# Deeper buffering of the source sweep: rings of four for marks, one-hot tiles and messages, and five PSUM banks for the gathers

A Trainium2 kernel in raw Bass, reviewed for correctness before it was run.

## The reference

~~~python
import numpy as np
import jax
import jax.numpy as jnp
def _softmax(x, axis=-1):
    return jax.nn.softmax(x, axis=axis)
def _gelu(x):
    return jax.nn.gelu(x, approximate=True)
def _silu(x):
    return jax.nn.silu(x)
def _sigmoid(x):
    return jax.nn.sigmoid(x)
def _layernorm(x, axis=-1, eps=1e-05):
    m = jnp.mean(x, axis=axis, keepdims=True)
    v = jnp.var(x, axis=axis, keepdims=True)
    return (x - m) / jnp.sqrt(v + eps)
def _scatter_add(tgt, idx, src, axis=0):
    return tgt.at[idx].add(src)
def _segment_sum(src, seg, n):
    return jax.ops.segment_sum(src, seg, n)
kernel_name = 'mk_gnn_resnorm_d4_gnn_r8_49c298'
def setup_inputs(seed: int=0):
    np.random.seed(seed)
    _w = jnp.asarray
    def _rec_inputs():
        import jax
        import jax.numpy as jnp
        _gk = jax.random.key(seed)
        x = -0.0005121 + 1.001 * jax.random.normal(jax.random.fold_in(_gk, 1), (12500, 32), jnp.float32)
        _s = jax.random.randint(jax.random.fold_in(_gk, 2), (200000,), 0, 12500, jnp.int32)
        _d = jax.random.randint(jax.random.fold_in(_gk, 3), (200000,), 0, 12500, jnp.int32)
        _loop = jnp.arange(12500, dtype=jnp.int32)
        src = jnp.concatenate([_s, _d, _loop])
        dst = jnp.concatenate([_d, _s, _loop])
        _o = jnp.argsort(dst, stable=True)
        src = src[_o]
        dst = dst[_o]
        edge_attr_32 = -8.16379e-05 + 0.999858 * jax.random.normal(jax.random.fold_in(_gk, 12), (412500, 32), jnp.float32)
        edge_weight = jax.random.uniform(jax.random.fold_in(_gk, 14), (412500,), jnp.float32, 0.0, 1)
        return (x, src, dst, edge_attr_32, edge_weight)
    x, src, dst, edge_attr_32, edge_weight = _rec_inputs()
    def _L0_gnn_setup():
        import jax, jax.numpy as jnp
        import numpy as np
        N_NODES = 12500
        N_EDGES = 200000
        D_FEAT = 32
        key = jax.random.key(seed)
        k1, k2, k3 = jax.random.split(key, 3)
        features = jax.random.normal(k1, (N_NODES, D_FEAT), dtype=jnp.float32)
        src = jax.random.randint(k2, (N_EDGES,), 0, N_NODES, dtype=jnp.int64)
        dst = jax.random.randint(k3, (N_EDGES,), 0, N_NODES, dtype=jnp.int64)
        return {'features': features, 'src': src, 'dst': dst}
    _L0_gnn_all = _L0_gnn_setup()
    _L0_gnn_in = {k: v for k, v in _L0_gnn_all.items() if k in ()}
    del _L0_gnn_all
    def _L1_gnn_setup():
        import jax, jax.numpy as jnp
        import numpy as np
        N_NODES = 12500
        N_EDGES = 400000
        D = 32
        N_LAYERS = 5
        def _gine_layer(x, edge_attr, src, dst, eps_l, W1_l, b1_l, W2_l, b2_l, n_nodes):
            msg = jax.nn.relu(x[src] + edge_attr)
            agg = jax.ops.segment_sum(msg, dst, num_segments=n_nodes)
            h = (1.0 + eps_l) * x + agg
            h = jax.nn.relu(h @ W1_l.T + b1_l)
            return h @ W2_l.T + b2_l
        key = jax.random.key(seed)
        ks = jax.random.split(key, 8)
        x = jax.random.normal(ks[0], (N_NODES, D), dtype=jnp.float32)
        edge_attr = jax.random.normal(ks[1], (N_EDGES, D), dtype=jnp.float32)
        edge_index = jax.random.randint(ks[2], (2, N_EDGES), 0, N_NODES, dtype=jnp.int64)
        eps = jnp.zeros((N_LAYERS,), dtype=jnp.float32)
        scale = 1.0 / np.sqrt(D)
        W1 = jax.random.normal(ks[3], (N_LAYERS, D, D), dtype=jnp.float32) * scale
        b1 = jax.random.normal(ks[4], (N_LAYERS, D), dtype=jnp.float32) * scale
        W2 = jax.random.normal(ks[5], (N_LAYERS, D, D), dtype=jnp.float32) * scale
        b2 = jax.random.normal(ks[6], (N_LAYERS, D), dtype=jnp.float32) * scale
        return {'x': x, 'edge_attr': edge_attr, 'eps': eps, 'W1': W1, 'b1': b1, 'W2': W2, 'b2': b2, 'edge_index': edge_index}
    _L1_gnn_all = _L1_gnn_setup()
    _L1_gnn_in = {k: v for k, v in _L1_gnn_all.items() if k in ('eps', 'W1', 'b1', 'W2', 'b2')}
    del _L1_gnn_all
    def _L2_gnn_setup():
        import jax, jax.numpy as jnp
        import numpy as np
        N_NODES = 12500
        N_EDGES = 200000
        F_IN = 32
        F_OUT = 32
        key = jax.random.key(seed)
        kx, kr, kc, kv, kw = jax.random.split(key, 5)
        x = jax.random.normal(kx, (N_NODES, F_IN), dtype=jnp.float32)
        rows = jnp.sort(jax.random.randint(kr, (N_EDGES,), 0, N_NODES, dtype=jnp.int64))
        cols = jax.random.randint(kc, (N_EDGES,), 0, N_NODES, dtype=jnp.int64)
        vals = jax.random.uniform(kv, (N_EDGES,), dtype=jnp.float32)
        weight = jax.random.normal(kw, (F_IN, F_OUT), dtype=jnp.float32) / np.sqrt(F_IN)
        return {'x': x, 'rows': rows, 'cols': cols, 'vals': vals, 'weight': weight}
    _L2_gnn_all = _L2_gnn_setup()
    _L2_gnn_in = {k: v for k, v in _L2_gnn_all.items() if k in ('weight',)}
    del _L2_gnn_all
    def _L3_gnn_setup():
        import jax, jax.numpy as jnp
        import numpy as np
        N_NODES = 12500
        N_EDGES = 250000
        C = 32
        key = jax.random.key(seed)
        k1, k2, k3, k4 = jax.random.split(key, 4)
        x = jax.random.normal(k1, (N_NODES, C), dtype=jnp.float32)
        edge_index = jax.random.randint(k2, (2, N_EDGES), 0, N_NODES, dtype=jnp.int64)
        initrange = 0.1
        w_src = jax.random.uniform(k3, (C,), dtype=jnp.float32, minval=-initrange, maxval=initrange)
        w_tgt = jax.random.uniform(k4, (C,), dtype=jnp.float32, minval=-initrange, maxval=initrange)
        gate_bias = jnp.zeros((1,), dtype=jnp.float32)
        return {'x': x, 'edge_index': edge_index, 'w_src': w_src, 'w_tgt': w_tgt, 'gate_bias': gate_bias}
    _L3_gnn_all = _L3_gnn_setup()
    _L3_gnn_in = {k: v for k, v in _L3_gnn_all.items() if k in ('w_src', 'w_tgt', 'gate_bias')}
    del _L3_gnn_all
    return {'x': x, 'src': src, 'dst': dst, 'edge_attr_32': edge_attr_32, 'edge_weight': edge_weight, 'L1_gnn_eps': _L1_gnn_in['eps'], 'L1_gnn_W1': _L1_gnn_in['W1'], 'L1_gnn_b1': _L1_gnn_in['b1'], 'L1_gnn_W2': _L1_gnn_in['W2'], 'L1_gnn_b2': _L1_gnn_in['b2'], 'L2_gnn_weight': _L2_gnn_in['weight'], 'L3_gnn_w_src': _L3_gnn_in['w_src'], 'L3_gnn_w_tgt': _L3_gnn_in['w_tgt'], 'L3_gnn_gate_bias': _L3_gnn_in['gate_bias']}
def reference(x, src, dst, edge_attr_32, edge_weight, L1_gnn_eps, L1_gnn_W1, L1_gnn_b1, L1_gnn_W2, L1_gnn_b2, L2_gnn_weight, L3_gnn_w_src, L3_gnn_w_tgt, L3_gnn_gate_bias):
    import jax
    import jax.numpy as jnp
    def _L0_gnn_ref(features, src, dst):
        import jax, jax.numpy as jnp
        import numpy as np
        N_NODES = 12500
        N_EDGES = 200000
        D_FEAT = 32
        messages = features[src]
        h = jax.ops.segment_sum(messages, dst, num_segments=N_NODES)
        return h
    def _L1_gnn_ref(x, edge_attr, eps, W1, b1, W2, b2, edge_index):
        import jax, jax.numpy as jnp
        import numpy as np
        N_NODES = 12500
        N_EDGES = 400000
        D = 32
        N_LAYERS = 5
        def _gine_layer(x, edge_attr, src, dst, eps_l, W1_l, b1_l, W2_l, b2_l, n_nodes):
            msg = jax.nn.relu(x[src] + edge_attr)
            agg = jax.ops.segment_sum(msg, dst, num_segments=n_nodes)
            h = (1.0 + eps_l) * x + agg
            h = jax.nn.relu(h @ W1_l.T + b1_l)
            return h @ W2_l.T + b2_l
        src = edge_index[0]
        dst = edge_index[1]
        n_nodes = x.shape[0]
        out = x
        for l in range(N_LAYERS):
            out = jax.nn.relu(_gine_layer(x, edge_attr, src, dst, eps[l], W1[l], b1[l], W2[l], b2[l], n_nodes))
        return out
    def _L2_gnn_ref(x, rows, cols, vals, weight):
        import jax, jax.numpy as jnp
        import numpy as np
        N_NODES = 12500
        N_EDGES = 200000
        F_IN = 32
        F_OUT = 32
        gathered = x[cols] * vals[:, None]
        z = jax.ops.segment_sum(gathered, rows, num_segments=x.shape[0])
        return z @ weight
    def _L3_gnn_ref(x, edge_index, w_src, w_tgt, gate_bias):
        import jax, jax.numpy as jnp
        import numpy as np
        N_NODES = 12500
        N_EDGES = 250000
        C = 32
        N = x.shape[0]
        src = edge_index[0]
        dst = edge_index[1]
        ones = jnp.ones(src.shape[0], dtype=x.dtype)
        deg = jax.ops.segment_sum(ones, src, num_segments=N)
        deg_inv_sqrt = jnp.where(deg > 0, deg ** (-0.5), 0.0)
        norm = deg_inv_sqrt[src] * deg_inv_sqrt[dst]
        x_j = x[src]
        x_i = x[dst]
        gate = jax.nn.sigmoid(x_j @ w_src + x_i @ w_tgt + gate_bias[0])
        msg = (norm * gate)[:, None] * x_j
        out = jax.ops.segment_sum(msg, dst, num_segments=N)
        return out
    edge_index = jnp.stack([src, dst])
    x = _layernorm(x + _L0_gnn_ref(x, src, dst), axis=-1)
    x = _layernorm(x + _L1_gnn_ref(x, edge_attr_32, L1_gnn_eps, L1_gnn_W1, L1_gnn_b1, L1_gnn_W2, L1_gnn_b2, edge_index), axis=-1)
    x = _layernorm(x + _L2_gnn_ref(x, src, dst, edge_weight, L2_gnn_weight), axis=-1)
    x = _layernorm(x + _L3_gnn_ref(x, edge_index, L3_gnn_w_src, L3_gnn_w_tgt, L3_gnn_gate_bias), axis=-1)
    return x
_drawn_inputs = setup_inputs
def setup_inputs(seed=0):
    import zlib
    import numpy as np
    out = dict(_drawn_inputs(seed))
    spreads = {'L1_gnn_eps': (0.0, 0.8)}
    factors = {'L1_gnn_b1': 8.0, 'L1_gnn_b2': 2.786, 'L3_gnn_w_src': 8.0, 'L3_gnn_w_tgt': 8.0}
    for name, (base, spread) in spreads.items():
        noise = np.random.default_rng([zlib.crc32(name.encode()), seed]).standard_normal(out[name].shape)
        drawn = base * np.exp(spread * noise) if base else spread * noise
        out[name] = jnp.asarray(drawn.astype(out[name].dtype))
    for name, factor in factors.items():
        out[name] = (out[name] * factor).astype(out[name].dtype)
    return out
~~~

## The kernel before

This version passed the check below.

Parts that the change does not touch are left out, as marked.

~~~python
from contextlib import ExitStack
import concourse.bass as bass
from concourse import mybir
F32 = mybir.dt.float32
BF16 = mybir.dt.bfloat16
F8 = mybir.dt.float8e4
I32 = mybir.dt.int32
I16 = mybir.dt.int16
ALU = mybir.AluOpType
ACT = mybir.ActivationFunctionType
X = mybir.AxisListType.X
P = 128
D = 32
G = 62
EC = P * G
HB = 98
NP = HB * P
BG = 14
BPC = HB // BG
SBG = 10
SBPC = -(-HB // SBG)
ROWS = P * HB
WIDE = 3 * 32 + 1
REC = D + 1
WIN = 256
YA = D + 1
BANK = 512
EPS = 1e-5
TILE = 125
QUAD = 4
FILLS = 16
LANES = 8
SPANS = ((0, 16), (16, 32), (32, 48), (48, 62))
BATCH = 8
WHOLE = (P - 1) // 16 * 16
RING = 4
FOUND = 5
LEAD = 3
class Chunk:
    def __init__(self, turn, slot):
        self.turn, self.slot = turn, slot
        self.number = 2 * turn + slot
class Block:
    layout = (BPC, BG)
    def __init__(self, turn, place):
        self.turn, self.place = turn, place
        self.per_chunk, self.n = self.layout
        self.per_turn = 2 * self.per_chunk
        self.number = self.per_turn * turn + place
        self.chunk = 2 * turn + place // self.per_chunk
        self.par = place // self.per_chunk
        self.b = place % self.per_chunk
        self.slot = place % 2
        self.third = self.number % 3
        self.h0 = self.n * self.b
        self.n = min(self.n, HB - self.h0)
        self.hs = slice(self.h0, self.h0 + self.n)
        self.across = slice(self.h0 * P, (self.h0 + self.n) * P)
    def ahead(self, k):
        past, place = divmod(self.place + k, self.per_turn)
        return type(self)(self.turn + past, place)
class PassBlock(Block):
    def __init__(self, b, chunk, count):
        self.b, self.chunk, self.count = b, chunk, count
        self.number = count * b + chunk
        self.h0 = BG * b
class SourceBlock(Block):
    layout = (SBPC, SBG)
def build_program(nc, x, src, dst, edge_attr, edge_weight, eps, w1, b1, w2, b2, w_lin, w_src, w_tgt,
                  gate_bias, out):
    N = x.shape[0]
    E = src.shape[0]
    L = eps.shape[0]
    NCH = -(-E // EC)
    TURNS = NCH // 2
    BLOCKS = NCH * BPC
    SBLOCKS = NCH * SBPC
    FULL = (NCH - 1) * EC
    LAST_P = (E - FULL) // G
    LAST_G = (E - FULL) % G
    NT = NP + 2 * P
    QUADS = E // (QUAD * TILE)
    TILES = QUAD * QUADS
    REST = N - (P - 1) * HB
    assert NCH % 2 == 0 and x.shape[1] == D and 0 < REST <= HB
    assert 96 <= LAST_P < P - 1 and LAST_G > 0 and E % (QUAD * TILE) == 0
    slot_dram = [nc.dram_tensor(f"slot_table{c}", (ROWS + EC, REC), F32, kind="Internal").ap() for c in range(NCH)]
    row_dram = nc.dram_tensor("row_table", (NCH, 2, HB, P), BF16, kind="Internal").ap()
    near_dram = nc.dram_tensor("source_marks", (NCH, P, HB * P // 2), BF16, kind="Internal").ap()
    far_dram = nc.dram_tensor("target_marks", (NCH, BPC, P, BG * P), BF16, kind="Internal").ap()
    w_dram = nc.dram_tensor("slot_weight", (NCH, P, HB), F32, kind="Internal").ap()
    x2p_dram = nc.dram_tensor("x2_parts", (NT, 3 * D), BF16, kind="Internal").ap()
    bp_dram = nc.dram_tensor("target_parts", (NT, 4), BF16, kind="Internal").ap()
    t_dram = nc.dram_tensor("node_table", (NT, D), F32, kind="Internal").ap()
    y_dram = nc.dram_tensor("gated_table", (NT, D + 2), F32, kind="Internal").ap()
    z_dram = nc.dram_tensor("sum_table", (NT, REC), F32, kind="Internal").ap()
    with ExitStack() as ctx:
        def sb(name, shape, dt=F32, scope=ctx):
            return scope.enter_context(nc.sbuf_tensor(name, shape, dt))
        def sem(name):
            return ctx.enter_context(nc.semaphore(name))
        banks = ctx.enter_context(nc.psum_tensor("banks", [P, 8, BANK], F32))
# ... lines 103 to 157 left out
        mid = ExitStack()
        lo_bc = sb("lo_bc", [P, HB * P], BF16, mid)
        rec_in = sb("rec_in", [P, BPC, BG, REC], F32, mid)
        parts = sb("parts", [P, HB, 3, D], BF16, mid)
        agg = sb("agg", [P, NT], F32, mid)
        hot_t = sb("hot_t", [P, 2, BG * P], BF16, mid)
        hot_d = sb("hot_d", [P, 2, BG // 2, WIN, 2], BF16, mid)
        msg = sb("msg", [P, 2, BG, 3 * D], BF16, mid)
        msg_more = sb("msg_more", [P, 2, BG * 3 * D], F32, mid)
        w_col = sb("w_col", [P, 2, HB], F32, mid)
        near_now = msg_more[:, 0, :].bitcast(BF16)[:, 0:SBG * P].rearrange("p (s m) -> p s m", s=2)
        near1 = lo_bc[:, 0:HB * P // 2]
        more = lo_bc[:, HB * P // 2:HB * P]
        in_groups = lambda words: words.rearrange("p (g q) -> p g q", g=BG)
        halved = lambda words: words.bitcast(BF16).rearrange("p (g q t) -> p g q t", g=BG, t=2)[:, :, :, 1]
        msg_words = [msg[:, :, :, :].rearrange("p s g q -> p (s g q)").bitcast(F32),
                     more[:, 2 * BG * P:2 * BG * P + 6 * BG * D].bitcast(F32),
                     msg_more[:, 0, :], msg_more[:, 1, :]]
        msg1 = [in_groups(words) for words in msg_words]
        top1 = [halved(words) for words in msg_words]
        by_window = lambda words: words.rearrange("p (a n t) -> p a n t", n=WIN, t=2)
        hot_d1 = [hot_d[:, 0], hot_d[:, 1], by_window(hot_t[:, :, :].rearrange("p s m -> p (s m)")),
                  by_window(more[:, 0:2 * BG * P])]
        mid.close()
        early.close()
        late = ExitStack()
# ... lines 184 to 191 left out
        target_sums = agg3[:, 5 * BG * P:5 * BG * P + HB * REC].rearrange("p (h f) -> p h f", f=REC)
        hot_d3 = sb("hot_d3", [P, 2, BG // 2, WIN, 2], BF16, late)
        hot_s = [hot_d3[:, r % 2, :, r // 2 * P:r // 2 * P + P, :] for r in range(4)]
        msg3 = sb("msg3", [P, 4, BG, 3 * D + 1], F32, late)
# ... lines 196 to 372 left out
        def _(sp):
# ... lines 374 to 485 left out
            def load_window(blk):
                if blk.number >= RING:
                    wait_alone(sp, gathered[2], blk.number - RING + 3)
                base = window_base(sp, blk.chunk + 1)
                sp.dma_start(x_win[:, blk.number % RING, :, :], x2p_dram[bass.ds(base, WIN), :].rearrange(
# ... lines 491 to 496 left out
            def fast():
# ... lines 498 to 523 left out
                for slot in (0, 1):
                    sp.wait_ge(near_out[slot], 16 + 16 * (SBLOCKS // 2))
                    sp.wait_ge(far_out[slot], 16 + 16 * (BLOCKS // 2))
                load_chunk(0, 0)
# ... lines 528 to 530 left out
                for blk, more in sweep(sp):
                    if blk.b == 1 and more >= BPC - 1:
                        sp.wait_ge(taken[3], blk.number)
                        load_chunk(blk.chunk + 1, 1 - blk.par)
                    if more >= BPC:
                        wait_alone(sp, gathered[3], blk.number + 3)
                        load_near(blk.ahead(BPC))
                        load_far(blk.ahead(BPC))
# ... lines 539 to 580 left out
        def _(pool):
# ... lines 582 to 602 left out
            def scatter_chunk(c, loads):
# ... lines 604 to 612 left out
                for g in range(G):
# ... lines 614 to 618 left out
                    pool.indirect_dma_start(
                        out=slot_dram[c.number], out_offset=bass.IndirectOffsetOnAxis(ap=idx_now[:, c.slot, g:g + 1], axis=0),
                        in_=recs[:, c.slot, g, :], in_offset=None).then_inc(scattered[lane], 16)
                wait_run(c, G)
            for number in range(NCH):
                scatter_chunk(Chunk(number // 2, number % 2), 4 if number == NCH - 1 else len(SPANS) + 1)
            wait_scattered(pool, NCH)
            def make_last(q, at, ring):
                for n in range(BLOCKS):
                    pool.wait_ge(rest_made[q], n + 1)
                    pool.tensor_tensor(msg3[:, n % ring, :, at + D:at + 2 * D], msg3[:, n % ring, :, at:at + D],
                                       top3[:, n % ring, :, at:at + D], ALU.subtract).then_inc(msg_made[q], 1)
            def fast():
                make_last(2, D + 1, RING)
# ... lines 633 to 637 left out
            def general():
# ... lines 639 to 642 left out
                for layer in range(4):
# ... lines 644 to 649 left out
                    with pool.Fori(0, QUADS) as t:
                        wait_alone(pool, ends_in[layer], 32 * t + 32)
                        for j in range(QUAD):
# ... lines 653 to 663 left out
                            pool.indirect_dma_start(
                                out=z_dram, out_offset=bass.IndirectOffsetOnAxis(ap=gen.target, axis=0),
                                in_=gen.totals, in_offset=None, compute_op=ALU.add).then_inc(tile_out[half][j], 16)
                            wait_alone(pool, tile_out[half][j], 16 * t + (past + 16))
                        pool.sem_inc(quads_done, 1)
# ... lines 669 to 673 left out
        def _(dve):
# ... lines 675 to 785 left out
            def nodes(layer, sums, fast):
# ... lines 787 to 855 left out
                if layer == 2:
# ... lines 857 to 865 left out
                    dve.drain()
                    v.tensor_scalar(room.b, room.b, room.bias, None, ALU.add)
                    dve.drain()
                    if fast:
                        v.tensor_copy(room.b_left, room.b)
                        v.memset(room.b_parts, 0.0)
                        dve.drain()
                        split(lambda q: parts3[:, :, q, 0:D], room.hs)
                        split(lambda q: parts3[:, :, q, D], room.a)
                        split(lambda q: room.b_parts[:, :, q], room.b_left)
                dve.drain().then_inc(ready[layer], 1)
            def make_hot_d(q, blk, hot):
                if q != 1:
                    dve.wait_ge(summed[q], blk.number + 1)
                half = blk.n // 2
                ids = lodl[:, bass.ds(blk.chunk, 1), HB + blk.h0:HB + blk.h0 + blk.n].rearrange(
                    "p c (a t) -> p (c a) t", t=2)
                steps = iota_d[:, :, :] if q == 3 else far_d
                v.tensor_tensor(hot[:, 0:half], ids.unsqueeze(2).to_broadcast([P, half, WIN, 2]),
                                steps.unsqueeze(1).to_broadcast([P, half, WIN, 2]), ALU.is_equal
                                ).then_inc(hot_d_made[q], 1)
            def make_hot_t(q, blk):
                dve.wait_ge(lo_in[blk.b], 16 * blk.chunk + (16 + 16 * NCH * q))
                dve.wait_ge(gathered[q], blk.number + 1)
                dve.wait_ge(near_kept, blk.number + 1)
                by_two = lambda tile: tile.rearrange("p (a t) -> p a t", t=2)
                v.tensor_tensor(by_two(hot_t[:, blk.slot, 0:blk.n * P]), by_two(lo_bc[:, blk.across]),
                                far_p.to_broadcast([P, blk.n * P // 2, 2]), ALU.is_equal).then_inc(hot_t_made[q], 1)
            def make_hot_td(blk):
                dve.wait_ge(dl_in[blk.number % BPC], 16 * (blk.number // BPC) + 16)
                if blk.number >= RING:
                    dve.wait_ge(gathered[2], blk.number - RING + 3)
                    dve.wait_ge(far_kept, 2 * (blk.number - RING) + 6)
                for k in (0, 1):
                    v.tensor_scalar(hot_td[:, blk.number % RING, k, :], dl_bc[:, room_of(blk)], part_col[:, 1 + k:2 + k],
                                    None, ALU.is_equal).then_inc(hot_t_made[2], 1)
            def add_sums(q, table, before_chunk, par, seen):
                dve.wait_ge(summed[q], seen)
                base = window_base(dve, before_chunk)
                dve.drain()
                nodes_of = table[0:3 * D, bass.ds(base, WIN)]
                v.tensor_tensor(nodes_of, nodes_of, banks[0:3 * D, 6 + par, 0:WIN], ALU.add).then_inc(added[q], 1)
            def start_sweep(q):
                if q != 2:
                    dve.sem_inc(added[q], 1)
            def sum_sources():
                start_sweep(0)
                v.tensor_copy(part_two[:, :], part_col[:, 1:2].to_broadcast([P, 2]))
                dve.drain()
                v.tensor_copy(banks[:, 5, 0:WIN], words_of(iota_d))
                v.tensor_copy(banks[:, 5, WIN:WIN + 1], part_two[:, :].bitcast(F32))
                dve.drain()
                first = SourceBlock(0, 0)
                make_hot_t(0, first)
                make_hot_t(0, first.ahead(1))
                for blk, more in source_sweep(dve):
                    if more >= 2:
                        make_hot_t(0, blk.ahead(2))
                    make_hot_d(0, blk, hot_d[:, blk.slot])
                    if blk.b == 1:
                        add_sums(0, agg, blk.chunk, 1 - blk.par, blk.number + 1)
                add_sums(0, agg, NCH, 1, SBLOCKS + 2)
                dve.drain().then_inc(added[0], 1)
            def sum_edges():
                start_sweep(1)
                v.tensor_copy(banks[:, 5, 0:WIN], words_of(iota_d))
                v.tensor_copy(banks[:, 5, WIN:WIN + 1], part_two[:, :].bitcast(F32))
                dve.drain()
                def take(blk):
                    dve.wait_ge(gathered[1], blk.number + 3)
                    dve.wait_ge(rec_back[blk.b], 16 * blk.chunk + 16)
                    if blk.number >= RING:
                        dve.wait_ge(summed[1], blk.number - RING + 3)
                    v.tensor_tensor(msg1[blk.number % RING][:, :, 0:D],
                                    banks[:, blk.number % FOUND, 0:BG * D].rearrange("p (g f) -> p g f", f=D),
                                    rec_in[:, blk.b, :, 0:D], ALU.add).then_inc(taken[1], 1)
                first = Block(0, 0)
                take(first)
                for blk, more in straight():
                    make_hot_d(1, blk, hot_d1[blk.number % RING])
                    whole, upper = msg1[blk.number % RING], top1[blk.number % RING]
                    dve.wait_ge(first_made, blk.number + 1)
                    v.tensor_tensor(whole[:, :, D:2 * D], whole[:, :, 0:D], upper[:, :, 0:D], ALU.subtract
                                    ).then_inc(rest_made[1], 1)
                    if more >= 1:
                        take(blk.ahead(1))
                    dve.wait_ge(rest_made[1], blk.number + 1)
                    v.tensor_tensor(whole[:, :, 2 * D:3 * D], whole[:, :, D:2 * D], upper[:, :, D:2 * D], ALU.subtract
# ... lines 954 to 958 left out
            def sum_targets():
# ... lines 960 to 962 left out
                def take(blk):
                    dve.wait_ge(gathered[2], blk.number + 3)
                    if blk.number >= RING:
                        dve.wait_ge(summed[2], blk.number - RING + 3)
                    v.tensor_tensor(msg3[:, blk.number % RING, :, 0:D], banks[:, blk.number % 2, 0:BG * D].rearrange(
                        "p (g f) -> p g f", f=D),
                        w_all[:, blk.chunk, blk.h0:blk.h0 + BG].unsqueeze(2).to_broadcast([P, BG, D]),
                        ALU.mult).then_inc(taken[2], 1)
                def subtract_first(blk):
                    r = blk.number % RING
                    dve.wait_ge(taken[2], blk.number + RING)
                    v.tensor_tensor(msg3[:, r, :, D + 1:2 * D + 1], msg3[:, r, :, 0:D], top3[:, r, :, 0:D],
                                    ALU.subtract).then_inc(rest_made[2], 1)
                def make_hot_s(blk):
                    if blk.number >= RING:
                        dve.wait_ge(summed[2], blk.number - RING + 3)
                    ids = lodl[:, blk.chunk, blk.h0:blk.h0 + BG].rearrange("p (a t) -> p a t", t=2)
                    v.tensor_tensor(hot_s[blk.number % RING], ids.unsqueeze(2).to_broadcast([P, BG // 2, P, 2]),
                                    iota_d[:, 0:P, :].unsqueeze(1).to_broadcast([P, BG // 2, P, 2]), ALU.is_equal
                                    ).then_inc(hot_d_made[2], 1)
                def keep_pass(b):
                    dve.wait_ge(summed[2], NCH * (b + 1) + 2)
                    sums = [(slice(BG * b + 5 * j, min(BG * b + 5 * j + 5, BG * b + BG)),
                             banks[:, 2 + 3 * (b % 2) + j, 0:min(5, BG - 5 * j) * WIDE].rearrange(
# ... lines 987 to 1015 left out
            def sum_gated():
# ... lines 1017 to 1020 left out
                def make_logits(blk):
                    dve.wait_ge(gathered[3], blk.number + 3)
                    v.tensor_reduce(logit[:, blk.slot, :], found(blk)[:, :, D:36], X, ALU.add
                                    ).then_inc(logits_made, 1)
                def take(blk):
                    dve.wait_ge(gated, blk.number + 1)
                    if blk.number >= 3:
                        dve.wait_ge(summed[3], blk.number)
                    v.tensor_tensor(msg3[:, blk.third, :, 0:D], found(blk)[:, :, 0:D],
                                    gate[:, blk.slot, :].unsqueeze(2).to_broadcast([P, BG, D]), ALU.mult
                                    ).then_inc(taken[3], 1)
                def subtract_first(blk):
                    dve.wait_ge(taken[3], blk.number + 1)
                    v.tensor_tensor(msg3[:, blk.third, :, D:2 * D], msg3[:, blk.third, :, 0:D],
                                    top3[:, blk.third, :, 0:D], ALU.subtract).then_inc(rest_made[3], 1)
# ... lines 1036 to 1128 left out
        def _(act):
# ... lines 1130 to 1134 left out
            act.dma_start(dst_n[LAST_P:LAST_P + 1, NCH - 1, 0:LAST_G], row(dst[E - LAST_G:E])).then_inc(dst_in, 16)
            act.dma_start(dst_n[LAST_P:LAST_P + 1, NCH - 1, LAST_G:G], row(dst[E - (G - LAST_G):E])
                          ).then_inc(dst_in, 16)
            for p in range(LAST_P + 1, P):
                act.dma_start(dst_n[p:p + 1, NCH - 1, :], row(dst[E - G:E])).then_inc(dst_in, 16)
            act.sem_inc(rows_copied, 1)
            act.sem_inc(prefix_copied, 4)
            for slot in (0, 1):
                act.sem_inc(rows_out[slot], 16)
                act.sem_inc(w_out[slot], 16)
                act.sem_inc(far_out[slot], 16)
                act.sem_inc(near_out[slot], 16)
            act.sem_inc(near_kept, 2)
            act.sem_inc(far_kept, 4)
            def copy_prefixes(c):
                act.wait_ge(grouped, c.number + 1)
                s.copy(in_group[:, :], banks[:, 0, 0:HB]).then_inc(group_copied, 1)
                act.wait_ge(before_used, c.number + 1)
                for k in range(FILLS):
                    n = 2 if k < FILLS - 1 else 1
                    act.wait_ge(prefixed, FILLS * c.number + k + 1)
                    s.copy(before[:, c.slot, 2 * k:2 * k + n, :, :].rearrange("p a h t -> p a t h"),
                           banks[:, 1 + k % 4, 0:2 * n * HB].rearrange("p (a t h) -> p a t h", t=2, h=HB)
                           ).then_inc(prefix_copied, 1)
            def copy_moved(c):
                act.wait_ge(moved_done, c.number + 2)
                s.copy(lodl[:, bass.ds(c.number, 1), :].rearrange("p c h -> p (c h)"), banks[:, 5, 0:2 * HB]
                       ).then_inc(lodl_made, 1)
                act.wait_ge(rows_turned, c.number + 1)
                act.wait_ge(rows_out[c.slot], 16 * c.turn + 16)
                s.copy(rows_now[:, c.slot, :], banks[0:HB, 6, 0:2 * P]).then_inc(rows_copied, 1)
                act.wait_ge(rows_copied, c.number + 2)
                act.dma_start(row_dram[bass.ds(c.number, 1), :, :, :].rearrange("c q h r -> h (c q) r"),
# ... lines 1168 to 1170 left out
            for c, last in chunks(act):
                if not last:
                    copy_prefixes(Chunk(c.turn + c.slot, 1 - c.slot))
                copy_moved(c)
# ... lines 1175 to 1180 left out
            def nodes(layer):
                room = rooms[layer]
                def copy_rows(g):
# ... lines 1184 to 1186 left out
                    m = len(groups[g]) * D
                    s.copy(room.inner[0:m, g % 2, :], banks[0:m, g % 2, 0:P]).then_inc(inner_copied[layer], 1)
                if layer == 2:
                    act.wait_ge(deg_made, 1)
# ... lines 1191 to 1205 left out
            def load_lo(blk):
                act.dma_start(lo_bc[:, blk.across],
                              row_dram[bass.ds(blk.chunk, 1), 0, blk.hs, :]
                              .rearrange("c h r -> c (h r)").to_broadcast([P, blk.n * P])
                              ).then_inc(lo_in[blk.b], 16)
            def load_rec(blk):
                act.dma_start(rec_in[:, blk.b, :, :].rearrange("p g q -> p (g q)"),
                              slot_dram[blk.chunk][0:ROWS, :]
                              .rearrange("(p h) q -> p h q", h=HB)[:, blk.h0:blk.h0 + BG, :]
                              .rearrange("p g q -> p (g q)")).then_inc(rec_back[blk.b], 16)
            def sum_sources():
                def keep_near(blk):
                    act.wait_ge(hot_t_made[0], blk.number + 1)
                    wait_alone(act, near_out[blk.slot], 16 * (SBPC * blk.turn + blk.place // 2) + 16)
                    s.copy(near_now[:, blk.slot, 0:blk.n * P // 2].bitcast(F8), hot_t[:, blk.slot, 0:blk.n * P],
                           saturate=False).then_inc(near_kept, 1)
                    act.wait_ge(near_kept, blk.number + 3)
                    act.dma_start(near_dram[bass.ds(blk.chunk, 1), :, halves(blk)].rearrange("c p s -> (c p) s"),
                                  near_now[:, blk.slot, 0:blk.n * P // 2]).then_inc(near_out[blk.slot], 16)
                first = SourceBlock(0, 0)
                for k in range(SBPC):
                    load_lo(first.ahead(k))
                keep_near(first)
                for blk, more in source_sweep(act):
                    act.wait_ge(gathered[0], blk.number + 3)
                    act.wait_ge(summed[0], blk.number + 1)
                    for j, n in ((0, 5), (1, blk.n - 5)):
                        s.copy(msg[:, blk.slot, 5 * j:5 * j + n, :].rearrange("p g f -> p (g f)"),
                               banks[:, 2 * blk.slot + j, 0:3 * D * n]).then_inc(taken[0], 1)
                    if more >= 1:
                        keep_near(blk.ahead(1))
                    if more >= SBPC:
                        load_lo(blk.ahead(SBPC))
                for slot in (0, 1):
                    act.wait_ge(near_out[slot], 16 + 16 * (SBLOCKS // 2))
            def sum_edges():
                def make_first(blk):
                    act.wait_ge(taken[1], blk.number + 1)
                    first = msg1[blk.number % RING][:, :, 0:D]
                    s.activation(first, first, ACT.Relu).then_inc(first_made, 1)
                def keep_weight(blk):
                    if blk.b == 0:
                        act.wait_ge(w_out[blk.par], 16 * blk.turn + 16)
                    s.copy(w_col[:, blk.par, blk.h0:blk.h0 + BG], rec_in[:, blk.b, :, D]).then_inc(w_copied, 1)
                    act.wait_ge(w_copied, blk.number + 1)
                    if blk.b == BPC - 1:
# ... lines 1252 to 1299 left out
            def general():
                for layer in range(4):
                    if layer == 3:
                        with act.Fori(0, TILES) as t:
                            act.wait_ge(gate_in, t + 1)
                            s.activation(gen.logit, gen.logit, ACT.Sigmoid).then_inc(gate_out, 1)
                    nodes(layer)
            fast_or_general(act, fast, general)
        @block.tensor
        def _(pe):
            t = nc.tensor
            pe.sem_inc(moved_done, 1)
            for q in range(4):
                pe.sem_inc(gathered[q], 2)
            pe.wait_ge(numbered, 9)
            pe.wait_ge(lows_made, 1)
            t.transpose(banks[0:NCH, 6, 0:P], low[:, :], ident[:, :])
            t.transpose(banks[0:NCH, 6, P:2 * P], high[:, :], ident[:, :]).then_inc(lows_turned, 1)
            pe.wait_ge(base_made, 1)
            t.matmul(banks[:, 6, 2 * P:2 * P + NCH], base_wide[:, :], ident[0:NCH, 0:NCH], start=True, stop=True
                     ).then_inc(base_spread, 1)
            pe.wait_ge(numbered, 10)
            def group_of(tile, g):
                return tile[:, g // 2, :, g % 2]
            def count_before(c):
                pe.wait_ge(hot_h_made, c.number + 1)
                for g in range(G):
                    mm = t.matmul(banks[:, 0, 0:HB], band[:, P - 1 - g:2 * P - 1 - g], group_of(hot_h[:, c.slot], g),
                                  start=(g == 0), stop=(g == G - 1))
                mm.then_inc(grouped, 1)
                for k in range(FILLS):
                    if k == 0:
                        pe.wait_ge(group_copied, c.number + 1)
                    pe.wait_ge(prefix_copied, FILLS * c.number + k + 1)
                    for j in range(4 if k < FILLS - 1 else 2):
                        g = 4 * k + j
                        sums = banks[:, 1 + k % 4, j * HB:(j + 1) * HB]
                        t.matmul(sums, below[:, :], group_of(hot_h[:, c.slot], g), start=True, stop=False)
                        mm = t.matmul(sums, earlier[:, g, :], in_group[:, :], start=False, stop=True)
                    mm.then_inc(prefixed, 1)
            def move(c):
                pe.wait_ge(moved_made, c.number + 1)
                for g in range(G):
                    mm = t.matmul(banks[:, 5, 0:2 * HB].rearrange("p (q h) -> p q h", q=2), group_of(hot_r, g),
                                  moved[:, :, g // 2, :, g % 2], start=(g == 0), stop=(g == G - 1))
                mm.then_inc(moved_done, 1)
                pe.wait_ge(lodl_made, c.number + 1)
                pe.wait_ge(rows_copied, c.number + 1)
                for q in (0, 1):
                    mm = t.matmul(banks[0:HB, 6, q * P:(q + 1) * P],
                                  lodl[:, bass.ds(c.number, 1), q * HB:(q + 1) * HB].rearrange("p c h -> p (c h)"),
                                  ident_bf[:, :], start=True, stop=True)
                mm.then_inc(rows_turned, 1)
            count_before(Chunk(0, 0))
            for c, last in chunks(pe):
# ... lines 1355 to 1361 left out
            def turn_sums(q, table):
                pe.wait_ge(added[q], NCH + 3)
                by_block = table[:, 0:NP].rearrange("k (l h) -> k h l", h=HB)
                for h in range(HB):
                    mm = t.matmul(grid[:, h, :], by_block[:, h, :], stack[:, :], start=True, stop=True)
                mm.then_inc(turned[q], 1)
            def nodes(layer):
                room = rooms[layer]
# ... lines 1370 to 1408 left out
            def start_sums(q):
                t.matmul(banks[0:3 * D, 7, 0:WIN], null[0:1, 0:3 * D], null[0:1, 0:WIN], start=True, stop=True
                         ).then_inc(summed[q], 2)
            def slots_of(blk, g):
                return slice(g * P, (g + 1) * P)
            def kept_of(blk, g):
                return slice((blk.h0 + g) * P, (blk.h0 + g + 1) * P)
            def sum_block(q, blk, rows, hot):
                pe.wait_ge(hot_d_made[q], blk.number + 1)
                if blk.b == 0:
                    pe.wait_ge(added[q], blk.chunk + 1)
                for g in range(blk.n):
                    mm = t.matmul(banks[0:3 * D, 6 + blk.par, 0:WIN], rows[:, g, :], hot[:, g // 2, :, g % 2], start=(blk.b == 0 and g == 0),
                                  stop=(blk.b == blk.per_chunk - 1 and g == blk.n - 1))
                mm.then_inc(summed[q], 1)
            def sum_sources():
                def gather(blk):
                    pe.wait_ge(hot_t_made[0], blk.number + 1)
                    for g in range(blk.n):
                        mm = t.matmul(banks[:, 2 * blk.slot + g // 5, 3 * D * (g % 5):3 * D * (g % 5 + 1)],
                                      hot_t[:, blk.slot, slots_of(blk, g)],
                                      parts[:, blk.h0 + g, :, :].rearrange("p q f -> p (q f)"), start=True, stop=True)
                    mm.then_inc(gathered[0], 1)
                first = SourceBlock(0, 0)
                gather(first)
                gather(first.ahead(1))
                for blk, more in source_sweep(pe):
                    pe.wait_ge(taken[0], 2 * blk.number + 2)
                    if more >= 2:
                        gather(blk.ahead(2))
                    sum_block(0, blk, msg[:, blk.slot], hot_d[:, blk.slot])
            def sum_edges():
                near = near1.bitcast(F8)
                def gather(blk):
                    pe.wait_ge(lo_in[blk.b], 16 * blk.chunk + (16 + 16 * NCH))
                    for g in range(BG):
                        for q in range(3):
                            mm = t.matmul(banks[:, blk.number % FOUND, D * g:D * g + D], near[:, kept_of(blk, g)],
                                          parts[:, blk.h0 + g, q, :], start=(q == 0), stop=(q == 2))
                    mm.then_inc(gathered[1], 1)
                first = Block(0, 0)
                for k in range(FOUND):
                    gather(first.ahead(k))
                for blk, more in straight():
                    if more >= FOUND:
                        pe.wait_ge(taken[1], blk.number + 1)
                        gather(blk.ahead(FOUND))
                    pe.wait_ge(msg_made[1], blk.number + 1)
                    sum_block(1, blk, top1[blk.number % RING], hot_d1[blk.number % RING])
            def sum_targets():
                def gather(n, turn, r):
                    pe.wait_ge(hot_t_made[2], 2 * n + 2)
                    pe.wait_ge(win_in[r], 16 * turn + 16)
                    for g in range(BG):
                        for k in (0, 1):
                            for q in range(3):
                                mm = t.matmul(banks[:, r % 2, D * g:D * g + D], hot_td[:, r, k, g * P:(g + 1) * P],
                                              x_win[:, r, k, q * D:(q + 1) * D], start=(k == 0 and q == 0),
                                              stop=(k == 1 and q == 2))
                    mm.then_inc(gathered[2], 1)
                def scatter(n, r, bank):
                    pe.wait_ge(hot_d_made[2], n + 1)
                    pe.wait_ge(msg_made[2], n + 1)
                    for g in range(BG):
                        at = WIDE * (g % 5)
                        mm = t.matmul(banks[:, bank + g // 5, at:at + WIDE], hot_s[r][:, g // 2, :, g % 2],
                                      top3[:, r, g, 0:WIDE], start=False, stop=False, skip_group_check=True)
                    mm.then_inc(summed[2], 1)
                def start_pass(b):
                    if b >= 2:
# ... lines 1479 to 1484 left out
                    if b == 0:
                        mm.then_inc(summed[2], 2)
                turns = NCH // RING
                def one_turn(b, i, last):
                    for r in range(RING):
                        n = NCH * b + RING * i + r
                        if not last or r < RING - 2:
                            past, ahead = divmod(r + 2, RING)
                            pe.wait_ge(taken[2], n + RING)
                            gather(n + 2, turns * b + i + past, ahead)
                        scatter(n, r, 2 + 3 * (b % 2))
# ... lines 1496 to 1502 left out
            def sum_gated():
                def gather(blk):
                    pe.wait_ge(lo_in[blk.b], 16 * blk.chunk + (16 + 32 * NCH))
                    pe.wait_ge(chunk_in[1][blk.par], 16 * blk.turn + 16)
                    wait_alone(pe, dl_in[blk.b], 16 * blk.chunk + (16 + 16 * NCH))
                    for g in range(BG):
# ... lines 1509 to 1512 left out
                        for k in (0, 1):
                            mm = t.matmul(banks[:, blk.third, at + YA:at + 36], hot_far[:, blk.b, k, slots_of(blk, g)],
                                          b_win[:, blk.par, k, 0:3], start=(k == 0), stop=(k == 1))
                    mm.then_inc(gathered[3], 1)
                first = Block(0, 0)
                for k in range(3):
                    gather(first.ahead(k))
                for blk, more in straight():
                    if more >= 3:
                        pe.wait_ge(taken[3], blk.number + 1)
                        gather(blk.ahead(3))
                    pe.wait_ge(msg_made[3], blk.number + 1)
# ... lines 1525 to 1555 left out
_INS = ["x", "src", "dst", "edge_attr_32", "edge_weight", "L1_gnn_eps", "L1_gnn_W1", "L1_gnn_b1",
        "L1_gnn_W2", "L1_gnn_b2", "L2_gnn_weight", "L3_gnn_w_src", "L3_gnn_w_tgt", "L3_gnn_gate_bias"]
def kernel(**inputs):
# ... lines 1559 to 1563 left out
    for name in _INS:
        a = np.ascontiguousarray(inputs[name])
        arrays[name] = a
        args.append(nc.dram_tensor(name, a.shape, mybir.dt.from_np(a.dtype), kind="ExternalInput").ap())
    n, d = inputs["x"].shape
    args.append(nc.dram_tensor("out", (n, d), F32, kind="ExternalOutput").ap())
# ... lines 1570 to 1573 left out
~~~

## The change

The change lets the engines run further apart in the first aggregation sweep. One-hot tiles, target windows and gathered messages each get four buffers in place of two, carved out of tiles that the sweep leaves idle (`rec_in`, the end of `hot_t`, the second part of `msg_more`). The gathers walk over five PSUM banks by half block, so the tensor engine refills a bank as soon as the one half that used it has been copied out. The semaphores' starting values and waits are moved to match the longer rings.

~~~diff
--- before.py
+++ after.py
@@ -34,8 +34,9 @@
 BATCH = 8
 WHOLE = (P - 1) // 16 * 16
 RING = 4
 FOUND = 5
+HALF = SBG // 2
 LEAD = 3
 class Chunk:
     def __init__(self, turn, slot):
         self.turn, self.slot = turn, slot
@@ -51,8 +52,9 @@
         self.par = place // self.per_chunk
         self.b = place % self.per_chunk
         self.slot = place % 2
         self.third = self.number % 3
+        self.fourth = place % RING
         self.h0 = self.n * self.b
         self.n = min(self.n, HB - self.h0)
         self.hs = slice(self.h0, self.h0 + self.n)
         self.across = slice(self.h0 * P, (self.h0 + self.n) * P)
@@ -167,8 +169,22 @@
         w_col = sb("w_col", [P, 2, HB], F32, mid)
         near_now = msg_more[:, 0, :].bitcast(BF16)[:, 0:SBG * P].rearrange("p (s m) -> p s m", s=2)
         near1 = lo_bc[:, 0:HB * P // 2]
         more = lo_bc[:, HB * P // 2:HB * P]
+        spare_words = rec_in[:, :, :, :].rearrange("p b g q -> p (b g q)").bitcast(BF16)
+        hot_d_flat = hot_d[:, :, :, :, :].rearrange("p r a n t -> p (r a n t)")
+        hot_t_flat = hot_t[:, :, :].rearrange("p s m -> p (s m)")
+        msg_flat = msg[:, :, :, :].rearrange("p s g q -> p (s g q)")
+        msg_more_flat = msg_more[:, :, :].rearrange("p s q -> p (s q)").bitcast(BF16)
+        wide_d, wide_t, wide_m = SBG * WIN, SBG * P, SBG * 3 * D
+        piece = lambda flat, first, n: flat[:, first:first + n]
+        windows_of = lambda flat: flat.rearrange("p (a n t) -> p a n t", n=WIN, t=2)
+        hot_d0 = [windows_of(piece(flat, k * wide_d, wide_d)) for flat in (hot_d_flat, spare_words) for k in (0, 1)]
+        hot_t0 = [piece(hot_t_flat, 0, wide_t), piece(hot_t_flat, wide_t, wide_t),
+                  piece(msg_more_flat, wide_t, wide_t), piece(msg_more_flat, 2 * wide_t, wide_t)]
+        msg0 = [flat.rearrange("p (g q) -> p g q", g=SBG) for flat in (
+            piece(msg_flat, 0, wide_m), piece(msg_flat, wide_m, wide_m), piece(hot_t_flat, 2 * wide_t, wide_m),
+            piece(msg_more_flat, 3 * wide_t, wide_m))]
         in_groups = lambda words: words.rearrange("p (g q) -> p g q", g=BG)
         halved = lambda words: words.bitcast(BF16).rearrange("p (g q t) -> p g q t", g=BG, t=2)[:, :, :, 1]
         msg_words = [msg[:, :, :, :].rearrange("p s g q -> p (s g q)").bitcast(F32),
                      more[:, 2 * BG * P:2 * BG * P + 6 * BG * D].bitcast(F32),
@@ -888,9 +904,9 @@
                 dve.wait_ge(lo_in[blk.b], 16 * blk.chunk + (16 + 16 * NCH * q))
                 dve.wait_ge(gathered[q], blk.number + 1)
                 dve.wait_ge(near_kept, blk.number + 1)
                 by_two = lambda tile: tile.rearrange("p (a t) -> p a t", t=2)
-                v.tensor_tensor(by_two(hot_t[:, blk.slot, 0:blk.n * P]), by_two(lo_bc[:, blk.across]),
+                v.tensor_tensor(by_two(hot_t0[blk.fourth][:, 0:blk.n * P]), by_two(lo_bc[:, blk.across]),
                                 far_p.to_broadcast([P, blk.n * P // 2, 2]), ALU.is_equal).then_inc(hot_t_made[q], 1)
             def make_hot_td(blk):
                 dve.wait_ge(dl_in[blk.number % BPC], 16 * (blk.number // BPC) + 16)
                 if blk.number >= RING:
@@ -915,17 +931,20 @@
                 v.tensor_copy(banks[:, 5, 0:WIN], words_of(iota_d))
                 v.tensor_copy(banks[:, 5, WIN:WIN + 1], part_two[:, :].bitcast(F32))
                 dve.drain()
                 first = SourceBlock(0, 0)
-                make_hot_t(0, first)
-                make_hot_t(0, first.ahead(1))
+                for k in range(RING):
+                    make_hot_t(0, first.ahead(k))
+                for k in (0, 1):
+                    make_hot_d(0, first.ahead(k), hot_d0[k])
                 for blk, more in source_sweep(dve):
+                    if more >= RING:
+                        make_hot_t(0, blk.ahead(RING))
                     if more >= 2:
-                        make_hot_t(0, blk.ahead(2))
-                    make_hot_d(0, blk, hot_d[:, blk.slot])
-                    if blk.b == 1:
+                        make_hot_d(0, blk.ahead(2), hot_d0[blk.ahead(2).fourth])
+                    if blk.b == 3:
                         add_sums(0, agg, blk.chunk, 1 - blk.par, blk.number + 1)
-                add_sums(0, agg, NCH, 1, SBLOCKS + 2)
+                add_sums(0, agg, NCH, 1, SBLOCKS + 4)
                 dve.drain().then_inc(added[0], 1)
             def sum_edges():
                 start_sweep(1)
                 v.tensor_copy(banks[:, 5, 0:WIN], words_of(iota_d))
@@ -1143,9 +1162,10 @@
                 act.sem_inc(rows_out[slot], 16)
                 act.sem_inc(w_out[slot], 16)
                 act.sem_inc(far_out[slot], 16)
                 act.sem_inc(near_out[slot], 16)
-            act.sem_inc(near_kept, 2)
+            act.sem_inc(near_kept, RING)
+            act.sem_inc(taken[0], 1)
             act.sem_inc(far_kept, 4)
             def copy_prefixes(c):
                 act.wait_ge(grouped, c.number + 1)
                 s.copy(in_group[:, :], banks[:, 0, 0:HB]).then_inc(group_copied, 1)
@@ -1216,23 +1236,24 @@
             def sum_sources():
                 def keep_near(blk):
                     act.wait_ge(hot_t_made[0], blk.number + 1)
                     wait_alone(act, near_out[blk.slot], 16 * (SBPC * blk.turn + blk.place // 2) + 16)
-                    s.copy(near_now[:, blk.slot, 0:blk.n * P // 2].bitcast(F8), hot_t[:, blk.slot, 0:blk.n * P],
+                    s.copy(near_now[:, blk.slot, 0:blk.n * P // 2].bitcast(F8), hot_t0[blk.fourth][:, 0:blk.n * P],
                            saturate=False).then_inc(near_kept, 1)
-                    act.wait_ge(near_kept, blk.number + 3)
+                    act.wait_ge(near_kept, blk.number + RING + 1)
                     act.dma_start(near_dram[bass.ds(blk.chunk, 1), :, halves(blk)].rearrange("c p s -> (c p) s"),
                                   near_now[:, blk.slot, 0:blk.n * P // 2]).then_inc(near_out[blk.slot], 16)
                 first = SourceBlock(0, 0)
                 for k in range(SBPC):
                     load_lo(first.ahead(k))
                 keep_near(first)
                 for blk, more in source_sweep(act):
-                    act.wait_ge(gathered[0], blk.number + 3)
+                    act.wait_ge(gathered[0], blk.number + RING + 1)
                     act.wait_ge(summed[0], blk.number + 1)
-                    for j, n in ((0, 5), (1, blk.n - 5)):
-                        s.copy(msg[:, blk.slot, 5 * j:5 * j + n, :].rearrange("p g f -> p (g f)"),
-                               banks[:, 2 * blk.slot + j, 0:3 * D * n]).then_inc(taken[0], 1)
+                    for j, n in ((0, HALF), (1, blk.n - HALF)):
+                        s.copy(msg0[blk.fourth][:, HALF * j:HALF * j + n, :],
+                               banks[:, (2 * blk.place + j) % FOUND, 0:3 * D * n].rearrange("p (g f) -> p g f", g=n)
+                               ).then_inc(taken[0], 1)
                     if more >= 1:
                         keep_near(blk.ahead(1))
                     if more >= SBPC:
                         load_lo(blk.ahead(SBPC))
@@ -1308,9 +1329,10 @@
         @block.tensor
         def _(pe):
             t = nc.tensor
             pe.sem_inc(moved_done, 1)
-            for q in range(4):
+            pe.sem_inc(gathered[0], RING)
+            for q in (1, 2, 3):
                 pe.sem_inc(gathered[q], 2)
             pe.wait_ge(numbered, 9)
             pe.wait_ge(lows_made, 1)
             t.transpose(banks[0:NCH, 6, 0:P], low[:, :], ident[:, :])
@@ -1421,23 +1443,27 @@
                     mm = t.matmul(banks[0:3 * D, 6 + blk.par, 0:WIN], rows[:, g, :], hot[:, g // 2, :, g % 2], start=(blk.b == 0 and g == 0),
                                   stop=(blk.b == blk.per_chunk - 1 and g == blk.n - 1))
                 mm.then_inc(summed[q], 1)
             def sum_sources():
-                def gather(blk):
+                pe.sem_inc(summed[0], 2)
+                def gather(blk, taken_before):
                     pe.wait_ge(hot_t_made[0], blk.number + 1)
                     for g in range(blk.n):
-                        mm = t.matmul(banks[:, 2 * blk.slot + g // 5, 3 * D * (g % 5):3 * D * (g % 5 + 1)],
-                                      hot_t[:, blk.slot, slots_of(blk, g)],
+                        if taken_before is not None and g % HALF == 0:
+                            pe.wait_ge(taken[0], taken_before + g // HALF)
+                        at = 3 * D * (g % HALF)
+                        mm = t.matmul(banks[:, (2 * blk.place + g // HALF) % FOUND, at:at + 3 * D],
+                                      hot_t0[blk.fourth][:, slots_of(blk, g)],
                                       parts[:, blk.h0 + g, :, :].rearrange("p q f -> p (q f)"), start=True, stop=True)
                     mm.then_inc(gathered[0], 1)
                 first = SourceBlock(0, 0)
-                gather(first)
-                gather(first.ahead(1))
+                gather(first, None)
+                gather(first.ahead(1), None)
                 for blk, more in source_sweep(pe):
-                    pe.wait_ge(taken[0], 2 * blk.number + 2)
                     if more >= 2:
-                        gather(blk.ahead(2))
-                    sum_block(0, blk, msg[:, blk.slot], hot_d[:, blk.slot])
+                        gather(blk.ahead(2), 2 * blk.number + 1)
+                    pe.wait_ge(taken[0], 2 * blk.number + 3)
+                    sum_block(0, blk, msg0[blk.fourth], hot_d0[blk.fourth])
             def sum_edges():
                 near = near1.bitcast(F8)
                 def gather(blk):
                     pe.wait_ge(lo_in[blk.b], 16 * blk.chunk + (16 + 16 * NCH))
~~~

## The check

The check is the build for the chip, then a run in the instruction-level simulator with its race detector on. The run must end, and the outputs must be finite and agree with the reference within bounds. The ways it can end:

A. it passes
B. a data race: two accesses to the same memory (SBUF, PSUM or DRAM) that nothing orders, a PSUM bank conflict among them
C. a semaphore race: a wait that different increments can meet, or an increment or clear that is not ordered with a wait and can change what the wait sees
D. deadlock or hang: instructions wait on each other for ever, whether the build finds the cycle, the simulator stops, or the run times out
E. NaN or inf turns up in an output or on the way
F. wrong values: finite, but they differ from the reference by more than the check allows
G. a read of memory that was never written or still holds another tile's data, or an access out of bounds
H. the build refuses the kernel: no space, an operand or instruction that the hardware rules do not allow, or a check of the builder such as low-precision accumulation
I. the chip stops the program with an error

## The review, before the run

Constants: NCH = 52, SBPC = 10, SBLOCKS = 520, 20 blocks per turn. A chunk's last block has n = 8. Both `place % RING` and `(2 * place + j) % FOUND` continue across turns, because 20 is a multiple of 4 and 40 is a multiple of 5.

**PSUM banks 0 to 4.** Half h = 2m + j of block m uses bank h % 5, last used by half h − 5.
- In PE iteration n, m = n + 2, so the earlier halves are 2n − 1 and 2n.
- `taken[0]` starts at 1, so those halves are out at 2n + 1 and 2n + 2.
- `gather(blk.ahead(2), 2 * blk.number + 1)` waits for exactly these at g = 0 and g = 5.
- Before `sum_block`, 2n + 3 means both halves of block n are copied.
- Half 4 is the first to use bank 4. The prefix copies that used it earlier are ordered by the index phase and the `lo_in` / `hot_t_made` chain, as for banks 1 to 3.
- Each half is at most 480 fp32, within the 512 of a bank. Bank 5 keeps the iota; banks 6 and 7 keep the sums.

**hot_t0.** `gathered[0]` and `near_kept` both start at 4. `make_hot_t` waits for n + 1 on each, so block n − 4 has been gathered and kept. ACT's waits of n + RING + 1 match its own and PE's counts. DVE makes 4 + 516 = 520 tiles.

**hot_d0 and msg0.** `summed[0]` starts at 2 from `start_sums` plus 2 from `pe.sem_inc(summed[0], 2)`. A wait for n + 1 therefore means block n − 4 is summed, which suits a ring of four. DVE makes 2 + 518 = 520 windows.

**add_sums.** At b == 3, `blk.number + 1` is 10c + 4, so 10c blocks are summed and the previous chunk is whole. The last wait, SBLOCKS + 4 = 524, is exact. `added[0]` still ends at 1 + 53 + 1 = 55 = NCH + 3. PE's wait at chunk c needs the add made in chunk c − 1, so there is no cycle.

**Deadlock.** DVE iteration n needs block n gathered (PE iteration n − 2), block n kept (end of ACT iteration n − 1) and block n − 2 summed. These need tiles that DVE made by iteration n − 4. ACT loads `lo_bc` ten blocks ahead, DVE reads four ahead, and a region is reloaded only after its block is gathered.

**Carving, in bf16 elements.**
- `hot_d` has 7168 and 5120 are used; `rec_in` has 6468 and 5120 are used.
- `hot_t`: tiles at 0 and 1280, a message at 2560 to 3520, of 3584.
- `msg`: 1920 of 2688.
- `msg_more`: `near_now` 0 to 1280, tiles to 3840, a message to 4800, of 5376.
- Nothing overlaps. Blocks of n = 8 write and read the same prefix, so no unwritten bytes are read.

**Handover to the edge sweep.** DVE passes 524 before it rewrites `hot_d` and `hot_t`. `rec_in` is next written by `load_rec`, whose calls lie in left-out lines. ACT leaves the sweep knowing only that block 516 is summed, while blocks 518 and 519 read windows in `rec_in`. This is safe if the first `load_rec` follows `nodes(0)`; a prefetch before that would race.

**Least trusted: `pe.sem_inc(summed[0], 2)`.** The `start_sums` matmul also raises this semaphore. The Trainium skill's page "PSUM — Partial Sum Buffer" says a sequencer-only increment may fire before an earlier matmul completes. Waits for 1 and 2 could then be met by either increment. Those waits guard only fresh slots. The first read of bank 7 waits for 4, which needs both, and block increments come later on PE. The values are safe; a strict detector could still object.

**Numerics.** The same products and the same order of accumulation; shapes of the copies and matmuls agree.

A 0.66, B 0.11, C 0.12, D 0.04, E 0.01, F 0.02, G 0.01, H 0.02, I 0.01

Forecast: A

## The result

The version failed with a semaphore race.

~~~text
SemaphoreRace: DVE (I-21676) waits for semaphore $163 summed0 >= 1, which can be met by PE (I-41659) (incremented it to 2) and also by PE (I-41660) (incremented it to 4): on hardware the wait may pass after either.
~~~

## The repair

A later version passed the same check. Against the failing version:

~~~diff
--- before.py
+++ after.py
@@ -1424,33 +1424,32 @@
                         if g >= 1:
                             project(g - 1)
                     else:
                         project(g)
                 if layer == 1:
                     project(len(groups) - 1)
             null = zeros[:, :].bitcast(BF16)
             def start_sums(q):
                 t.matmul(banks[0:3 * D, 7, 0:WIN], null[0:1, 0:3 * D], null[0:1, 0:WIN], start=True, stop=True
-                         ).then_inc(summed[q], 2)
+                         ).then_inc(summed[q], RING if q == 0 else 2)
             def slots_of(blk, g):
                 return slice(g * P, (g + 1) * P)
             def kept_of(blk, g):
                 return slice((blk.h0 + g) * P, (blk.h0 + g + 1) * P)
             def sum_block(q, blk, rows, hot):
                 pe.wait_ge(hot_d_made[q], blk.number + 1)
                 if blk.b == 0:
                     pe.wait_ge(added[q], blk.chunk + 1)
                 for g in range(blk.n):
                     mm = t.matmul(banks[0:3 * D, 6 + blk.par, 0:WIN], rows[:, g, :], hot[:, g // 2, :, g % 2], start=(blk.b == 0 and g == 0),
                                   stop=(blk.b == blk.per_chunk - 1 and g == blk.n - 1))
                 mm.then_inc(summed[q], 1)
             def sum_sources():
-                pe.sem_inc(summed[0], 2)
                 def gather(blk, taken_before):
                     pe.wait_ge(hot_t_made[0], blk.number + 1)
                     for g in range(blk.n):
                         if taken_before is not None and g % HALF == 0:
                             pe.wait_ge(taken[0], taken_before + g // HALF)
                         at = 3 * D * (g % HALF)
                         mm = t.matmul(banks[:, (2 * blk.place + g // HALF) % FOUND, at:at + 3 * D],
                                       hot_t0[blk.fourth][:, slots_of(blk, g)],
                                       parts[:, blk.h0 + g, :, :].rearrange("p q f -> p (q f)"), start=True, stop=True)
~~~

## Which parts matter

Each of these was run through the same check:

- only the part of the repair at lines 1433 to 1433 (from `).then_inc(summed[q], 2)`) of the failing version: failed with a semaphore race, as before
- only the part of the repair at lines 1447 to 1447 (from `pe.sem_inc(summed[0], 2)`) of the failing version: deadlocked ("DeadlockException: Deadlock detected! / simulate(): machine quiescent with 53 timeline(s) still parked — deadlock: /   core 0 I-19632: parked on SemWait { wait: SyncWait { sync_type: semaphore, id: 158, ant_name: Some("rest_made2"), wait_mode: sem_ge_imm, wait_value: Some(1), wait_reg: None }, receive_overhead_ns: 35 }")

## Why

**The fault.** Two PE instructions give `summed[0]` its starting value of 4. `start_sums` attaches `.then_inc(summed[q], 2)` to a matmul, and `sum_sources` opens with the new line `pe.sem_inc(summed[0], 2)`.

The message names PE I-41659 (count to 2) and PE I-41660 (count to 4). Both add 2, so the amounts alone do not tell them apart. The numbers are neighbours, and the code after `pe.sem_inc` goes straight on to the gathers, so the matmul of `start_sums` followed by the `sem_inc` is the reading that fits. The line that calls `start_sums` is left out.

The waiter is DVE at `summed0 >= 1`. In `sum_sources`, DVE calls `make_hot_d(0, first.ahead(k), hot_d0[k])` for k = 0 and 1, and `make_hot_d` runs `dve.wait_ge(summed[q], blk.number + 1)`. Block 0 gives the wait for 1. In the code shown it is the only DVE wait for 1 on this semaphore, since `add_sums` first asks for 4.

That wait needs one count, and each increment alone supplies two. The first is tied to the completion of a matmul and the second is a separate semaphore instruction. Nothing makes the second wait for the matmul to complete, so either can be the one that releases DVE. By the same arithmetic, DVE's wait for block 1 (2) is just as ambiguous. The ACT waits `act.wait_ge(summed[0], blk.number + 1)` for blocks 0 and 1 ask for 1 and 2 as well, but ACT first passes `act.wait_ge(gathered[0], blk.number + RING + 1)`, which needs a gather that PE completes after both increments. The message names one wait.

In the version before, the matmul's single increment of 2 was the only source of the starting value, so the waits for 1 and 2 had one cause.

**The repair.** It has two halves:
- `start_sums` now increments by `RING if q == 0 else 2`.
- `pe.sem_inc(summed[0], 2)` is gone.

The starting value stays 4 but comes from one increment on one matmul. The waits for 1 to 4 have a single cause again, and later counts come from `sum_block` alone.

The partial runs show that both halves are needed. Raising the matmul's increment alone leaves two increments (4 and 2), and the semaphore race returns as before. The start would then also be 6, so waits would pass two blocks early; the result shown for that run is only the race.

Deleting the `sem_inc` alone leaves a start of 2. With 520 blocks the semaphore ends at 522. The loop's waits can still be met, by count. After the loop, DVE stands at `add_sums(0, agg, NCH, 1, SBLOCKS + 4)`, which waits for 524. The holder would be two further increments by PE, but PE's last `sum_block` has already been counted.

DVE therefore never reaches `dve.drain().then_inc(added[0], 1)`, and `turn_sums` on PE never sees `NCH + 3`. The printed timeline, parked on `rest_made2`, fits this as a consequence: Pool waits in `make_last(2, ...)` for a subtraction that DVE would make in a later sweep. The message does not name the wait for 524; that step is counted from the code.

The repair cures the ambiguity and does not hide it: the start is signalled once, by the completion of a matmul. The rings, the carved buffers, the five-bank walk and the new starts of `gathered[0]`, `near_kept` and `taken[0]` are unchanged in the version that passed, so they have no part in the failure.

## On a chip

The early release itself is real: the Trainium skill's page "PSUM — Partial Sum Buffer" counts semaphore operations as sequencer-only instructions, whose increments can fire while an earlier matmul is still in flight. Wrong data does not follow from the lines shown: the ambiguous waits guard first writes to fresh slots, and DVE's first read of bank 7 in this sweep waits for 4, which cannot be reached before the `start_sums` matmul completes, because block matmuls complete after it. This rests on that page and the visible code; the left-out lines could still hold a dependence.

## The review in hindsight

The review named the cause and chose another letter. Under "Least trusted" it wrote "Waits for 1 and 2 could then be met by either increment", which is almost the definition of case C and almost the tool's message. The step that went wrong is the close of that paragraph: "The values are safe; a strict detector could still object."

It let harmless values count in the version's favour, without checking what the detector judges. A wait for 1 against two increments of 2 that are not ordered by completion is a race whatever the wait guards, unless what the engine has already waited for meets it. `make_hot_d` shows the wait, `start_sums` and the first line of `sum_sources` show the two increments, and all three were visible. C deserved far more than 0.12.

Its counting holds up. The starting value of 4 and "SBLOCKS + 4 = 524, is exact" fit the runs: the version that passed keeps both, and the run with the `sem_inc` deleted deadlocked. The version that passed also leaves the rings, the bank walk and the carving as they were, and the `rec_in` handover drew no objection there.

## What to carry to other kernels

When a deeper ring needs a larger starting count, enlarge the one increment that already sets it, and do not add a second increment beside it that nothing orders with the first. For the smallest waits on each changed semaphore, list every increment that could be the one to meet them; an increment attached to a matmul and a bare `sem_inc` behind it are not ordered by program order. If such a wait has two possible causes and nothing orders them, the check can report a semaphore race even when the guarded memory looks safe. When the increments are merged, keep the total, because waits further on count on it.
